# A change to a kernel

A Trainium2 kernel in raw Bass. Each change is traced through the code before it is run; then its result is given, and at the end why.

## The inputs

From the reference program:

~~~python
kernel_name = 'mk_perceiver_d1_seqx_r2_65d08a'
~~~

The reference program's inputs, by name, type and shape:

~~~text
x: float32 [16, 64, 512]
ctx_1024: float32 [16, 1601, 512]
L0_xattn_Wq: float32 [512, 512]
L0_xattn_bq: float32 [512]
L0_xattn_Wk: float32 [512, 512]
L0_xattn_bk: float32 [512]
L0_xattn_Wv: float32 [512, 512]
L0_xattn_bv: float32 [512]
L0_attn_Wq: float32 [64, 512]
L0_attn_Wk: float32 [64, 512]
L0_attn_Wphi: float32 [64]
L0_attn_Wy_w: float32 [512, 512]
L0_attn_Wy_b: float32 [512]
L0_attn_We_w: float32 [512, 64]
L0_attn_We_b: float32 [512]
L0_ffn_gate_weight: float32 [8, 512]
L0_ffn_e_score_correction_bias: float32 [8]
L0_ffn_gate_proj: float32 [8, 256, 512]
L0_ffn_up_proj: float32 [8, 256, 512]
L0_ffn_down_proj: float32 [8, 512, 256]
~~~

## The kernel

This version passes the check below. Parts that the changes do not touch are left out, as marked.

~~~python
from contextlib import ExitStack
import concourse.bass as bass
from concourse import mybir
F32 = mybir.dt.float32
F32R = mybir.dt.float32r
I32 = mybir.dt.int32
ALU = mybir.AluOpType
ACT = mybir.ActivationFunctionType
AX = mybir.AxisListType
ds = bass.ds
LN_EPS = 1e-5
EPS_RHO = 1e-8
ROOT_EPS_RHO = 1e-4
EPS_DEN = 1e-9
EPS_TOPK = 1e-20
P = 128
def perceiver_kernel(nc, x, ctx, ctx_t, wq, bq, wk, bk, wv_t, bv, wqk_t, wphi, wy_t, wy_b, we_t, we_b,
                     gate_t, gate_bias, gu_t, down_t, out):
    B, SQ, D = x.shape
    SK = ctx.shape[1]
    A = wphi.shape[0]
    E, _, I2 = gu_t.shape
    I = I2 // 2
    KD = D // P
    NP = B * SQ // P
    BP = P // SQ
    NCH = 4
    CW = -(-SK // NCH)
    NT = -(-SK // P)
    TAIL = SK - (NT - 1) * P
    GROUPS = [(0, 4), (4, 7), (7, 10), (10, 13)]
    RING = 10
    NC8 = SQ * SQ // 512
    LOW = 8
    POOL_CONSTS = 14
    GATE_CONSTS = POOL_CONSTS + 5
# ... lines 37 to 42 stand in the diff
    LOADS = []
    for lo_tile, hi_tile in STAGE:
        whole_tiles = WHOLE[len(LOADS) > 0]
        for i in range(lo_tile, hi_tile):
            LOADS += [i] * (1 if i - lo_tile < whole_tiles else 2)
    FIRST_B = LOADS.index(STAGE[1][0])
    NGU, NDN = 8, 7
    FAR = 8192.0
    DUMP = 2 * NP * P
    assert (B, SQ, D, A, NT, I) == (16, 64, 512, 64, 13, 256) and BP == 2
    def width(c):
        return min(CW, SK - c * CW)
    x_pairs = x.rearrange("(p b) s d -> p (b s) d", b=BP)
    out_rows = out.rearrange("b s d -> (b s) d").rearrange("(t p) d -> t p d", p=P)
    ctx_flat = ctx.rearrange("b t d -> (b t) d")
    ctx_t_rows = ctx_t.rearrange("b (k p) t -> p (b k) t", p=P)
    n3d = nc.dram_tensor("n3d", [NP * P, D], F32).ap()
    ys = nc.dram_tensor("ys", [DUMP + NTILE * P, D], F32).ap()
    with ExitStack() as stack:
        base = (nc.sbuf_base + 63) // 64 * 64
        cursor = [base]
        def place(name, shape, dt=F32, at=None):
            n = 4
            for s in shape[1:]:
                n *= s
            where = cursor[0] if at is None else at
            if at is None:
                cursor[0] += (n + 31) // 32 * 32
            return nc.alloc_sbuf_tensor_at(name, shape, dt, offset=where)
        def region(nbytes):
            where = cursor[0]
            cursor[0] += nbytes
            return where
        CHUNK = BP * KD * CW * 4
        at_keys = region(NCH * CHUNK)
        keys = place("keys", [P, NCH, BP * KD, CW], at=at_keys)
        gu_raw = [place(f"gu_raw{j}", [P, KD, I2], at=at_keys + 8192 * j) for j in range(2)]
        dn_raw = [place("dn_raw0", [P, I // P, D], at=at_keys + 32768), None,
                  place("dn_raw2", [P, I // P, D], at=at_keys + 36864), None,
                  place("dn_raw4", [P, I // P, D], at=at_keys + 28672)]
        xg = [place(f"xg{j}", [P, D], at=at_keys + 40960 + 2048 * j) for j in range(4)]
        x3t_mid = [place(f"x3t{j}", [P, KD, P], at=at_keys + 24576 + 2048 * (j - 4)) for j in (4, 5)]
        one_hot = place("one_hot", [P, 2, NP, HALF], at=at_keys + 24576)
        plan = {}
        at_plan = [at_keys + 16384]
        for name, n in (("iota_p", HALF), ("grid", 2 * NP * 24), ("spot", 2 * NP * 24), ("slot_m", 2 * NP * E),
                        ("started", 16 * 2 * E), ("over", E * E), ("base_m", 2 * E * E), ("slot_e", NP * E), ("hide", NP * E),
                        ("single", NP * E), ("wanted", len(LOADS) * 2)):
            plan[name] = place(name, [P, n], at=at_plan[0])
            at_plan[0] += (n * 4 + 31) // 32 * 32
        assert at_plan[0] <= at_keys + 24576
        at_plan[0] = at_keys + 40960 + 4 * 2048
        for name, n in (("pos", (NP + 1) * E), ("half_at", 24), ("chunk_at", E + 1), ("dump_at", 2 * NTILE),
                        ("token_id0", 2 * NP), ("token_id1", 2 * NP), ("parts", 2 * E), ("base", 2 * E), ("past", E),
                        ("whole", 1), ("room", 1), ("fit", E), ("used_whole", E), ("used_half", E), ("used", E), ("after", E),
                        ("top", E), ("step", E), ("shift", E), ("slot", 2 * NP), ("slot_i", 2 * NP), ("within", 2 * NP),
                        ("start_of", 2 * NP), ("value", 2 * NP), ("expert_f", 16), ("expert_n", 16)):
            plan[name] = place(name, [P, n], I32 if name in ("slot_i", "within", "expert_n") else F32, at=at_plan[0])
            at_plan[0] += (n * 4 + 31) // 32 * 32
        assert at_plan[0] <= at_keys + NCH * CHUNK
        x1t_lo2 = place("x1t_lo2", [P, KD, 512], F32R, at=at_keys + (NCH - 1) * CHUNK)
        at_vals = region(BP * RING * D * 4)
        vals = place("vals", [P, RING, BP, D], at=at_vals)
        wq_sb = place("wq_sb", [P, KD, D], at=at_vals)
        wk_sb = place("wk_sb", [P, KD, D], at=at_vals + 8192)
        bq_rep = place("bq_rep", [P, KD, P], at=at_vals + 36864)
        bk_rep = place("bk_rep", [P, KD, P], at=at_vals + 32768)
        v_rep = place("v_rep", [P, D], at=at_vals + 34816)
        gu_raw += [place(f"gu_raw{j}", [P, KD, I2], at=at_vals + 8192 * (j - 2)) for j in (2, 3, 4)]
        dn_raw[1] = place("dn_raw1", [P, I // P, D], at=at_vals + 24576)
        dn_raw[3] = place("dn_raw3", [P, I // P, D], at=at_vals + 28672)
        dn_raw.append(place("dn_raw5", [P, I // P, D], at=at_vals + 36864))
        at_proj = region(4 * KD * D * 4)
        wv_hi = place("wv_hi", [P, KD, D], F32R, at=at_proj)
        wv_lo = place("wv_lo", [P, KD, D], F32R, at=at_proj + 8192)
        wv_raw = place("wv_raw", [P, KD, D], F32, at=at_proj + 8192)
        wy_hi = place("wy_hi", [P, KD, D], F32R, at=at_proj + 16384)
        wy_lo = place("wy_lo", [P, KD, D], F32R, at=at_proj + 24576)
        wy_raw = place("wy_raw", [P, KD, D], F32, at=at_proj + 24576)
        dn_raw.append(place("dn_raw6", [P, I // P, D], at=at_proj + 4096))
# ... lines 123 to 180 left out
        sel = place("sel", [P, NC8, P], F32R)
# ... lines 182 to 184 left out
        ex_parts = place("ex_parts", [P, 512], F32R, at=at_exs + 2048)
        sel_f = place("sel_f", [P, NC8, P], at=at_exs)
# ... lines 187 to 208 left out
        last_grid = place("last_grid", [P, 2 * NP, 2], at=at_probs + 4096)
        row_w = place("row_w", [P, 1], at=at_probs + 4096 + 128)
        last_token = place("last_token", [P, 1], at=at_probs + 4096 + 160)
        for name, n in (("choice1", 2 * E), ("grp1", E), ("grank1", E), ("gmask1", E), ("kept1", 2 * E), ("rank1", 2 * E),
                        ("index1", 2 * E), ("higher1", 2), ("s12", 2 * NP), ("wsum", NP), ("winv", NP),
                        ("score_m", 2 * NP * E)):
            small[name] = place(name, [P, n], at=at_late[0])
            at_late[0] += (n * 4 + 31) // 32 * 32
        assert at_late[0] <= late_end, at_late[0] - late_end
        assert cursor[0] <= nc.sbuf_usable_end, cursor[0]
        ps = stack.enter_context(nc.psum_tensor("ps", [P, 8, 512], F32))
        TRA, TRB, OUT, ACC = 4, 5, 6, 7
        def sem(name):
            return stack.enter_context(nc.semaphore(name))
        x_all_in, bias_in = sem("x_all_in"), sem("bias_in")
        wqk_in = [sem(f"wqk_in{k}") for k in range(KD)]
        x_all_in2 = sem("x_all_in2")
        proj_in, small_in = sem("proj_in"), sem("small_in")
        keys_in = [sem(f"keys_in{c}") for c in range(NCH)]
        vals_in = [sem(f"vals_in{g}") for g in range(len(GROUPS))]
        x_in_sem = sem("x_in_sem")
        gu_in = [sem(f"gu_in{j}") for j in range(NGU)]
        dn_in = [sem(f"dn_in{j}") for j in range(NDN)]
        xg_in = [sem(f"xg_in{j}") for j in range(4)]
        n3_out = sem("n3_out")
        o_out = [sem(f"o_out{j}") for j in range(2)]
        got_in = [sem(f"got_in{c}") for c in range(4)]
        plan_const, ids_mm, ids_ok, one_hot_ok, grid_ok, xt_f_ok = (sem("plan_const"), sem("ids_mm"), sem("ids_ok"),
                                                                    sem("one_hot_ok"), sem("grid_ok"), sem("xt_f_ok"))
        out_done = sem("out_done")
        zeros_out, last_ok, row_w_mm = sem("zeros_out"), sem("last_ok"), sem("row_w_mm")
        pool_const, bk_rep_ok, phi_ok, bwe_ok, vec_const = (sem("pool_const"), sem("bk_rep_ok"), sem("phi_ok"),
                                                            sem("bwe_ok"), sem("vec_const"))
        sel_ok = sem("sel_ok")
        m_mm, m_hi_ok, m_lo_ok, vrep_mm, bias_mm, bias_ok = (sem("m_mm"), sem("m_hi_ok"), sem("m_lo_ok"),
                                                             sem("vrep_mm"), sem("bias_mm"), sem("bias_ok"))
        ln1_stat, ln1_sd, ln1_rs, ln1_ok, ln1_tr, ln1_hi, ln1_lo, cq_ok = (
            sem("ln1_stat"), sem("ln1_sd"), sem("ln1_rs"), sem("ln1_ok"), sem("ln1_tr"), sem("ln1_hi"),
            sem("ln1_lo"), sem("cq_ok"))
        q_mm, q_ok = sem("q_mm"), sem("q_ok")
        wsplit_hi, wsplit_lo = sem("wsplit_hi"), sem("wsplit_lo")
        q_ready, xb_ready, scored, max_step, ebias_ok, exp_done = (sem("q_ready"), sem("xb_ready"), sem("scored"),
                                                                   sem("max_step"), sem("ebias_ok"), sem("exp_done"))
        probs_tr, pt_act, pt_dve, pv_done, rinv_step, attended_ok = (sem("probs_tr"), sem("pt_act"), sem("pt_dve"),
                                                                     sem("pv_done"), sem("rinv_step"),
                                                                     sem("attended_ok"))
        o_tr, o_hi, o_lo, vproj, x1_ok, ln2_stat, ln2_sd, ln2_rs, ln2_ok = (
            sem("o_tr"), sem("o_hi"), sem("o_lo"), sem("vproj"), sem("x1_ok"), sem("ln2_stat"), sem("ln2_sd"),
            sem("ln2_rs"), sem("ln2_ok"))
        n_tr, n_f, n_hi, n_lo, qk_mm, qk_ok, vy_mm, vy_ok = (sem("n_tr"), sem("n_f"), sem("n_hi"), sem("n_lo"),
                                                             sem("qk_mm"), sem("qk_ok"), sem("vy_mm"), sem("vy_ok"))
        relu_act = sem("relu_act")
        z_ok, relu_ok, root_ok, s16_mm, s16_max, s16_sub, s16_exp, ex_hi_ok, ex_parts_ok = (
            sem("z_ok"), sem("relu_ok"), sem("root_ok"), sem("s16_mm"), sem("s16_max"),
            sem("s16_sub"), sem("s16_exp"), sem("ex_hi_ok"), sem("ex_parts_ok"))
        ex_tr, ex_t_ok, spread, prod, ew_red, ew_ok, den_mm, den_ok, rden_ok, part_mm, tmp_ok, x2_ok = (
            sem("ex_tr"), sem("ex_t_ok"), sem("spread"), sem("prod"), sem("ew_red"), sem("ew_ok"), sem("den_mm"),
            sem("den_ok"), sem("rden_ok"), sem("part_mm"), sem("tmp_ok"), sem("x2_ok"))
        st3_ok = sem("st3_ok")
        ln3_stat, ln3_sd, ln3_rs, ln3_ok, x3_tr, x3_f = (sem("ln3_stat"), sem("ln3_sd"), sem("ln3_rs"), sem("ln3_ok"),
                                                         sem("x3_tr"), sem("x3_f"))
        logit_mm, score_ok, gate_step, picked_ok, count_mm, counts_ok, expert_ok, w12_ok, restored = (
            sem("logit_mm"), sem("score_ok"), sem("gate_step"), sem("picked_ok"), sem("count_mm"),
            sem("counts_ok"), sem("expert_ok"), sem("w12_ok"), sem("restored"))
        xt_tr, gu_mm, silu_ok, h_ok, h_tr, ht_ok, down_mm, o_ok, y_ok = (
            sem("xt_tr"), sem("gu_mm"), sem("silu_ok"), sem("h_ok"), sem("h_tr"),
            sem("ht_ok"), sem("down_mm"), sem("o_ok"), sem("y_ok"))
        block = stack.enter_context(nc.Block())
        LOOP = 2
        GU, XT, HT, O = 0, 1, 2, 3
        COUNT_BANK = (XT, ACC)
        LOGIT_BANK = (OUT, GU, TRB)
        IDS_BANK = (GU, OUT)
        SPREAD = [0, 1, 2, 3]
        X3_BANK = [ACC, TRB, ACC, TRA, GU, XT, ACC, TRA]
        LATE_SPREAD = [TRA, ACC, OUT, TRB]
        def loads_of(i):
            return [n for n, tile in enumerate(LOADS) if tile == i]
        def last_pair(t):
            return isinstance(t, int) and t == NP - 1
# ... lines 289 to 295 stand in the diff
            return ps[:, X3_BANK[t], :].rearrange("p (k n) -> p k n", k=KD)
        def row(p):
            return rows[:, ds(p * D, D)]
        Y_AT = [t // 2 * 4 + (1, 4)[t % 2] for t in range(NP)]
        def wait_picks(eng, t):
            if t < 4:
                eng.wait_ge(got_in[t], 32)
            else:
                eng.wait_ge(keys_in[t - 4], NP * 16 + 32)
        def wait_apart(eng, semaphore, value):
            if not isinstance(value, int):
                value = eng.snap(value)
            eng.wait_ge(x_all_in, 16)
            eng.wait_ge(semaphore, value)
        def split3(pe, out_ap, left_hi, left_lo, right_hi, right_lo, first, last):
            pe.matmul(out_ap, left_hi, right_hi, start=first, stop=False)
            pe.matmul(out_ap, left_hi, right_lo, start=False, stop=False)
            return pe.matmul(out_ap, left_lo, right_hi, start=False, stop=last)
        @block.sync
        def _(sp):
            half = NP // 2
            x_rows = x_pairs.rearrange("n p d -> p n d")
            for k in range(KD):
                sp.dma_start(wq_sb[:, k, :], wq[k * P:(k + 1) * P, :]).then_inc(wqk_in[k], 16)
            sp.dma_start(rows3[:, 0:half, :], x_rows[:, 0:half, :]).then_inc(x_all_in, 16)
            sp.dma_start(rows3[:, half:, :], x_rows[:, half:, :]).then_inc(x_all_in2, 16)
            def load_keys(p, c):
                if not (isinstance(p, int) and p == 0):
                    sp.wait_ge(scored, p * NCH - NCH + c + 1)
                sp.dma_start(keys[:, c, :, 0:width(c)],
                             ctx_t_rows[:, ds(p * (BP * KD), BP * KD), c * CW:c * CW + width(c)]
                             ).then_inc(keys_in[c], 16)
            def load_vals(p, g):
                lo, hi = GROUPS[g]
                slot = lo % RING
                first = isinstance(p, int) and p == 0
                into = vals_first if first and g == 3 else vals
                if g == 3 and not first:
                    sp.wait_ge(pv_done, p * 4 + 1)
                elif not first:
                    sp.wait_ge(pv_done, p * 4)
                for b in range(BP):
                    full = hi - lo if hi < NT else hi - lo - 1
                    start = (p * BP + b) * SK
                    sp.dma_start(into[:, slot:slot + full, b, :],
                                 ctx_flat[ds(start + lo * P, full * P), :].rearrange("(n p) d -> p n d", p=P)
                                 ).then_inc(vals_in[g], 16)
                    if hi == NT:
                        sp.dma_start(into[0:TAIL, slot + full, b, :],
                                     ctx_flat[ds(start + (NT - 1) * P, TAIL), :]).then_inc(vals_in[g], 16)
            def load_x(p):
                if not (isinstance(p, int) and p == 0):
                    sp.wait_ge(x1_ok, p)
                sp.dma_start(x_in[:], x_pairs[p]).then_inc(x_in_sem, 16)
            load_keys(0, 0)
            load_keys(0, 1)
            sp.dma_start(wv_raw[:], wv_t.rearrange("(k p) n -> p k n", p=P)).then_inc(proj_in, 16)
            sp.dma_start(wy_raw[:], wy_t.rearrange("(k p) n -> p k n", p=P)).then_inc(proj_in, 16)
            load_keys(0, 2)
            sp.wait_ge(vrep_mm, 1)
            sp.wait_ge(bias_mm, 2)
            load_vals(0, 0)
            load_vals(0, 1)
            sp.wait_ge(cq_ok, NP)
            load_vals(0, 2)
            sp.wait_ge(q_mm, 2 * KD)
            load_keys(0, 3)
            load_x(0)
            load_vals(0, 3)
            def pair_loads(p):
                load_keys(p, 0)
                load_keys(p, 1)
                load_keys(p, 2)
                load_keys(p, 3)
                load_x(p)
                for g in range(4):
                    load_vals(p, g)
            with sp.Fori(1, NP - 1) as p:
                pair_loads(p)
            def store_n3(t):
# ... lines 376 to 448 left out
        def _(pool):
# ... lines 450 to 481 left out
            def pair_inputs(p):
                if not (isinstance(p, int) and p == 0):
# ... lines 484 to 528 left out
            pool.wait_ge(ids_ok, 1)
# ... lines 530 to 536 left out
            pool.wait_ge(ids_ok, 2)
# ... lines 538 to 557 left out
        def _(act):
# ... lines 559 to 575 left out
            def root1(h):
                at = slice(4 * h, 4 * h + 4)
# ... lines 578 to 600 left out
            act.copy(sel[:], sel_f[:]).then_inc(sel_ok, 1)
            def exp_scores(p):
                if not (isinstance(p, int) and p == 0):
# ... lines 604 to 606 left out
                if isinstance(p, int) and p == NP - 2:
# ... lines 608 to 680 left out
            def copy_ht(i):
# ... lines 682 to 684 left out
                act.copy(ht[i % 2][:], ps[:, HT, 0:I].rearrange("p (n q) -> p n q", q=P)).then_inc(ht_ok, 1)
# ... lines 686 to 690 left out
            def both(t, cross, pairwise):
                first_gate = isinstance(t, int) and t == NP - 2
# ... lines 693 to 787 left out
        def _(dve):
# ... lines 789 to 807 left out
            def apply1(h):
                at = slice(4 * h, 4 * h + 4)
# ... lines 810 to 819 left out
            def low_x1(t):
                at = slice((t % 4) * P, (t % 4 + 1) * P)
# ... lines 822 to 876 left out
            def row_max(p):
# ... lines 878 to 882 left out
                if not (isinstance(p, int) and p == 0):
# ... lines 884 to 908 left out
            def copy_qk(p):
                dve.wait_ge(qk_mm, p + 1)
                if not (isinstance(p, int) and p == 0):
# ... lines 912 to 961 left out
            def parts_of_ex(p):
                dve.wait_ge(ex_hi_ok, p + 1)
                dve.scalar_tensor_tensor(out=ex_parts[:], in0=ex_hi[:].bitcast(F32), scalar=sm["minus_low"][:, 0:1],
# ... lines 965 to 991 left out
            def products(p, lo, hi):
                for c in range(lo, hi):
                    dve.wait_ge(spread, p * NC8 + c + 1)
                    v = plane[:, c * 512:(c + 1) * 512]
                    dve.scalar_tensor_tensor(out=v, in0=v, scalar=-ROOT_EPS_RHO, in1=ps[:, spread_bank(p, c), :],
                                             op0=ALU.add, op1=ALU.mult).then_inc(prod, 1)
            def sum_products(p, half):
                dve.wait_ge(prod, p * NC8 + (half + 1) * NC8 // 2)
# ... lines 1000 to 1091 left out
                dve.tensor_tensor(sm["after"][:], sm["base"][:, 0:E], sm["parts"][:, 0:E], ALU.add)
# ... lines 1093 to 1147 left out
            def measure_full():
# ... lines 1149 to 1154 left out
                dve.tensor_copy(total, ps[:, COUNT_BANK[0], n:n + E]).then_inc(counts_ok, 1)
                dve.wait_ge(counts_ok, 1)
# ... lines 1157 to 1193 left out
            def plan_rest():
# ... lines 1195 to 1197 left out
                dve.tensor_tensor(sm["pos"][:, NA * E:(NP + 1) * E].rearrange("p (t e) -> p t e", e=E),
                                  ps[:, COUNT_BANK[1], 0:3 * E].rearrange("p (t e) -> p t e", e=E),
                                  sm["shift"][:, :].unsqueeze(1).to_broadcast([P, 3, E]), ALU.add).then_inc(counts_ok, 1)
                dve.wait_ge(counts_ok, 2)
# ... lines 1202 to 1211 left out
            def take_ids(g):
# ... lines 1213 to 1220 left out
                dve.tensor_scalar(token_i[:, lo:hi], row_i[:, lo:hi], NP * P - 1, None, ALU.bitwise_and).then_inc(ids_ok, 1)
# ... lines 1222 to 1238 left out
            def prepare_last():
                dve.wait_ge(w12_ok, 1)
                halves = slice(2 * (NTILE - 1 - STAGE[1][0]), 2 * (NTILE - STAGE[1][0]))
# ... lines 1242 to 1276 left out
            def both(t, pairwise, ending):
                first_gate = isinstance(t, int) and t == NP - 2
# ... lines 1279 to 1324 left out
                if pairwise:
                    products(t - 1, 6, NC8)
# ... lines 1327 to 1382 left out
            products(6, 6, NC8)
# ... lines 1384 to 1399 left out
            products(7, 4, NC8)
# ... lines 1401 to 1435 left out
        def _(pe):
# ... lines 1437 to 1500 left out
            def scores(p, chunks):
                if 0 in chunks:
                    pe.wait_ge(q_ready, p + 1)
                for c in chunks:
                    pe.wait_ge(keys_in[c], p * 16 + 16)
                    if isinstance(p, int) and p == 0:
                        pe.wait_ge(q_ok, c + 1)
                    elif isinstance(p, int) and p == 1:
                        pe.wait_ge(exp_done, c + 1)
                    else:
                        pe.wait_ge(prod, p * NC8 - 2 * NC8 + c + 5)
# ... lines 1512 to 1517 left out
            def first_part(p):
                pe.wait_ge(ex_t_ok, p + 1)
                if last_pair(p):
                    pe.wait_ge(prod, NP * NC8)
                pe.matmul(ps[:, TRB, 0:2], ex_t[:], small["ones"][:], start=True, stop=True).then_inc(den_mm, 1)
                if not (isinstance(p, int) and p == NP - 1):
# ... lines 1524 to 1535 left out
            def pairwise_qk(p):
                pe.wait_ge(n_f, p + 1)
                if isinstance(p, int) and p == NP - 3:
                    pe.wait_ge(x3_f, 2)
                if not (isinstance(p, int) and p == 0):
# ... lines 1541 to 1547 left out
            def values_y(p, lo, hi):
                if lo == 0:
                    pe.wait_ge(n_lo, p + 1)
                    pe.wait_ge(x1_ok, p + 1)
                    if isinstance(p, int) and p == NP - 3:
                        pe.wait_ge(x3_f, 3)
                    if isinstance(p, int) and p == 0:
# ... lines 1555 to 1560 left out
            def turn_probs(p, pairwise, groups=range(4)):
                for g in groups:
                    lo, hi = GROUPS[g]
                    if g < 3:
                        pe.wait_ge(exp_done, p * NCH + -(-hi * P // CW))
                    if g == 0 and not pairwise:
                        pe.wait_ge(q_ok, 2 * KD)
                    if g == 0 and pairwise:
                        pe.wait_ge(n_lo, p)
                    if g == 0 and isinstance(p, int) and p == NP - 2:
                        pe.wait_ge(x3_f, 4)
                    if g == 1 and pairwise:
                        pe.wait_ge(qk_ok, p)
                    if g == 2:
                        pe.wait_ge(pt_dve, p * 2 + 1)
                    if g == 3:
                        pe.wait_ge(pt_act, p * 2 + 1)
                    for n in range(lo, hi):
                        w = P if n < NT - 1 else TAIL
                        ins = pe.transpose(ps[0:w, TRA + g % 2, (n - lo) * P:(n - lo + 1) * P],
                                           probs[:, n * P:n * P + w], ident[:])
                    ins.then_inc(probs_tr, 1)
            def attend(p, g, tiles=None):
                lo, hi = GROUPS[g] if tiles is None else tiles
                if g % 2 == 0:
                    pe.wait_ge(pt_dve, p * 2 + g // 2 + 1)
                else:
                    pe.wait_ge(pt_act, p * 2 + g // 2 + 1)
                if g == 0 and not (isinstance(p, int) and p < 2):
                    pe.wait_ge(tmp_ok, p - 1)
                if g == 0 and isinstance(p, int) and p == NP - 2:
                    pe.wait_ge(score_ok, 1)
                pe.wait_ge(vals_in[g], (p + 1) * (64 if GROUPS[g][1] == NT else 32))
                source = vals_first if g == 3 and isinstance(p, int) and p == 0 else vals
                for n in range(lo, hi):
                    w = P if n < NT - 1 else TAIL
                    for b in range(BP):
                        ins = pe.matmul(ps[b * SQ:(b + 1) * SQ, OUT, :], probs_t[0:w, n, b * SQ:(b + 1) * SQ],
                                        source[0:w, n % RING, b, :], start=(n == 0), stop=(n == NT - 1))
                if hi == GROUPS[g][1]:
                    ins.then_inc(pv_done, 1)
            def turn_attended(p):
                pe.wait_ge(attended_ok, p + 1)
                for k in range(KD):
                    ins = pe.transpose(ps[:, TRA, k * P:(k + 1) * P], norm[:, k * P:(k + 1) * P], ident[:])
                ins.then_inc(o_tr, 1)
            def pairwise_scores(p):
                if isinstance(p, int) and p == 0:
                    pe.wait_ge(phi_ok, 8)
                if not (isinstance(p, int) and p == NP - 1):
                    pe.wait_ge(pt_act, p * 2 + 4)
                for c in range(NC8):
                    if c % 4 == 0:
                        pe.wait_ge(root_ok, p * 2 + c // 4 + 1)
                    j = c % 4
                    ins = pe.matmul(ps[32 * j:32 * j + 32, TRB, :], phi_sel[:, c // 4, :],
                                    plane[:, c * 512:(c + 1) * 512], start=(c < 4), stop=(c >= 4))
                ins.then_inc(s16_mm, 1)
            def project(p):
                pe.wait_ge(o_hi, p + 1)
                if isinstance(p, int) and p == 0:
                    pe.wait_ge(wsplit_lo, 1)
                else:
                    pe.wait_ge(vy_ok, p)
                for k in range(KD):
                    pe.matmul(ps[:, ACC, :], nt_hi[:, k, :], wv_hi[:, k, :], start=(k == 0), stop=False)
                    pe.matmul(ps[:, ACC, :], nt_hi[:, k, :], wv_lo[:, k, :], start=False, stop=False)
                pe.wait_ge(o_lo, p + 1)
                for k in range(KD):
                    ins = pe.matmul(ps[:, ACC, :], nt_lo[:, k, :], wv_hi[:, k, :], start=False, stop=(k == KD - 1))
                ins.then_inc(vproj, 1)
            def turn_ex(p):
                pe.wait_ge(s16_exp, p + 1)
                for m in range(4):
                    ins = pe.transpose(ps[:, TRB, m * P:(m + 1) * P], ex[:, m * P:(m + 1) * P], ident[:])
                ins.then_inc(ex_tr, 1)
            def spread_ex(p, lo, hi):
                if lo == 0:
                    pe.wait_ge(ex_parts_ok, p + 1)
                    if last_pair(p):
                        pe.wait_ge(vy_ok, NP)
                        pe.wait_ge(x2_ok, NP - 1)
                        pe.wait_ge(ex_t_ok, NP)
                    else:
# ... lines 1645 to 1655 stand in the diff
                               4: (exp_done, NP * NCH), 5: (exp_done, NP * NCH), 6: (prod, NP * NC8), 7: (prod, NP * NC8)}[t]
                pe.wait_ge(free, count)
                for k in range(KD):
                    ins = pe.transpose(ps[:, X3_BANK[t], k * P:(k + 1) * P], rows3[:, t, k * P:(k + 1) * P], ident[:])
                ins.then_inc(x3_tr, 1)
            def logits(t):
                g = set_of(t)
                pe.wait_ge(x3_f, t + 1)
                if t == 0:
                    pe.wait_ge(small_in, 16 * 10)
                    pe.wait_ge(tmp_ok, NP - 3)
                if t == 6:
                    pe.wait_ge(den_ok, 2 * NP)
                j = t - SETS[g][0]
                for k in range(KD):
                    ins = pe.matmul(ps[:, LOGIT_BANK[g], j * E:(j + 1) * E], x3t[t][:, k, :],
                                    gate_sb[:, k, :], start=(k == 0), stop=(k == KD - 1))
                ins.then_inc(logit_mm, 1)
            def count(g):
                lo, hi = ((0, NA), (NA, NP))[g]
                T = hi - lo
                picked = small["picked"][:, lo * E:(hi + 1) * E]
                pe.wait_ge(picked_ok, g + 2)
                pe.wait_ge(x3_f, (NA, NP - 1)[g])
                pe.matmul(ps[:, COUNT_BANK[g], 0:(T + 1) * E], lower[:], picked, start=True, stop=False)
                for t in range(T):
                    ins = pe.matmul(ps[:, COUNT_BANK[g], (t + 1) * E:(T + 1) * E].rearrange(
                                        "p (u e) -> p u e", e=E), ones_sq[:],
                                    picked[:, t * E:(t + 1) * E].unsqueeze(1).to_broadcast([P, T - t, E]),
                                    start=False, stop=(t == T - 1))
                ins.then_inc(count_mm, 1)
            def ids(g):
                T = (NA, NP)[g]
                n = 2 * (STAGE[g][1] - STAGE[g][0])
                pe.wait_ge(one_hot_ok, g + 1)
# ... lines 1691 to 1696 stand in the diff
                for t in range(T):
                    for w in range(2):
                        ins = pe.matmul(ps[0:HALF, IDS_BANK[g], 0:n], one_hot[:, w, t, :], grid[:, w * T + t, :],
                                        start=(t == 0 and w == 0), stop=(t == T - 1 and w == 1))
                ins.then_inc(ids_mm, 1)
# ... lines 1702 to 1708 stand in the diff
                    ins = pe.transpose(ps[:, XT, k * P:(k + 1) * P],
                                       xg[i % 4][:, :].rearrange("p (q k) -> p k q", k=KD)[:, k, :], ident[:])
                ins.then_inc(xt_tr, 1)
            def gate_up(i):
                pe.wait_ge(xt_f_ok, i + 1)
                loads = loads_of(i)
                for n in loads:
                    pe.wait_ge(gu_in[n % NGU], 16 * (n // NGU + 1))
                if i:
                    pe.wait_ge(h_ok, i)
                else:
                    pe.wait_ge(ids_ok, 1)
                rows_each = P // len(loads)
                for k in range(KD):
                    for j, n in enumerate(loads):
                        at = slice(j * rows_each, (j + 1) * rows_each)
                        ins = pe.matmul(ps[at, GU, :], xt_f[i % 2][:, k, at], gu_raw[n % NGU][:, k, :], start=(k == 0),
                                        stop=(k == KD - 1))
                ins.then_inc(gu_mm, 1)
            def turn_h(i):
                pe.wait_ge(h_ok, i + 1)
                if i:
                    pe.wait_ge(ht_ok, i)
                else:
                    pe.wait_ge(prod, NP * NC8 - NC8)
                for n in range(2):
                    ins = pe.transpose(ps[:, HT, n * P:(n + 1) * P],
                                       h_sb[:, :].rearrange("p (q n) -> p n q", n=2)[:, n, :], ident[:])
                ins.then_inc(h_tr, 1)
            def down(i):
                pe.wait_ge(ht_ok, i + 1)
                loads = loads_of(i)
                for n in loads:
                    pe.wait_ge(dn_in[n % NDN], 16 * (n // NDN + 1))
                if i:
                    pe.wait_ge(o_ok, i)
                rows_each = P // len(loads)
                for k in range(I // P):
                    for j, n in enumerate(loads):
                        at = slice(j * rows_each, (j + 1) * rows_each)
                        ins = pe.matmul(ps[at, O, :], ht[i % 2][:, k, at], dn_raw[n % NDN][:, k, :], start=(k == 0),
                                        stop=(k == I // P - 1))
                ins.then_inc(down_mm, 1)
            def both(t, pairwise, ending):
                first_gate = isinstance(t, int) and t == NP - 2
                scores(t, (0, 1))
                scores(t, (2,))
                if ending:
                    second_part(t - 2)
                if pairwise:
                    norm_t(t - 1)
                if first_gate:
                    turn_x3(0)
                    turn_x3(1)
                scores(t, (3,))
                if first_gate:
                    turn_x3(2)
                if pairwise:
                    pairwise_qk(t - 1)
                if first_gate:
                    turn_x3(3)
                    logits(0)
                    logits(1)
                    logits(2)
                    logits(3)
                if pairwise:
                    values_y(t - 1, 0, 3)
                turn_probs(t, pairwise, (0, 1))
                if pairwise:
                    values_y(t - 1, 3, 4)
                turn_probs(t, pairwise, (2, 3))
                attend(t, 0)
                attend(t, 1)
                if pairwise:
                    pairwise_scores(t - 1)
                attend(t, 2)
                if pairwise:
                    turn_ex(t - 1)
                attend(t, 3, (GROUPS[3][0], GROUPS[3][0] + 1))
                if pairwise:
                    spread_ex(t - 1, 0, 4)
                attend(t, 3, (GROUPS[3][0] + 1, NT))
                if pairwise:
                    spread_ex(t - 1, 4, NC8)
                turn_attended(t)
                if pairwise:
                    first_part(t - 1)
                project(t)
            both(0, False, False)
            both(1, True, False)
            with pe.Fori(LOOP, NP - 2) as t:
                both(t, True, True)
            both(NP - 2, True, True)
            scores(7, (0, 1))
            second_part(5)
            scores(7, (2,))
            norm_t(6)
            scores(7, (3,))
            pairwise_qk(6)
            values_y(6, 0, KD)
            turn_probs(7, True, (0, 1))
            turn_x3(4)
            turn_x3(5)
            turn_probs(7, True, (2, 3))
            logits(4)
            logits(5)
            attend(7, 0)
            attend(7, 1)
            count(0)
            pairwise_scores(6)
# ... lines 1819 to 1836 stand in the diff
            turn_h(0)
            gate_up(1)
            second_part(6)
            turn_x(2)
            down(0)
            pairwise_scores(7)
            turn_h(1)
            gate_up(2)
            turn_ex(7)
            spread_ex(7, 0, 4)
            turn_x(3)
            down(1)
            spread_ex(7, 4, NC8)
            turn_h(2)
            gate_up(3)
            turn_x(4)
            down(2)
            first_part(7)
            turn_x3(6)
            second_part(7)
            turn_h(3)
            gate_up(4)
            turn_x3(7)
            logits(6)
            logits(7)
            turn_x(5)
            down(3)
            turn_h(4)
            gate_up(5)
            count(1)
            turn_x(6)
            down(4)
            turn_h(5)
            gate_up(6)
            ids(1)
            turn_x(7)
            down(5)
            turn_h(6)
            gate_up(7)
            down(6)
            turn_h(7)
            turn_x(8)
            down(7)
            def weights_of_rows():
                pe.wait_ge(last_ok, 1)
                n = 2 * NP
                for j in range(n):
                    ins = pe.matmul(ps[0:HALF, TRA, 0:2], one_hot[:, j // NP, j % NP, :], last_grid[:, j, :],
                                    start=(j == 0), stop=(j == n - 1))
                ins.then_inc(row_w_mm, 1)
            def sum_last(t):
                if t == 0:
                    pe.wait_ge(o_ok, NTILE)
                    pe.wait_ge(w12_ok, 1 + NP)
                whole = t % 2
                ins = pe.matmul(ps[:, t, :], hit[:, t * P:(t + 1) * P], o_sb[(NTILE - 1) % 2][:], start=True, stop=bool(whole))
                if not whole:
                    at = slice(t // 2 * P, (t // 2 + 1) * P)
                    wait_picks(pe, t)
                    pe.matmul(ps[:, t, :], vy[:, at], got[0][:, t, :], start=False, stop=False)
                    ins = pe.matmul(ps[:, t, :], we2[:, at], got[1][:, t, :], start=False, stop=True)
                ins.then_inc(down_mm, 1)
            for i in range(8, NTILE):
                gate_up(i)
                if i + 1 < NTILE:
                    turn_x(i + 1)
                if 8 < i < NTILE - 1:
                    down(i - 1)
                turn_h(i)
                if i == 12:
                    weights_of_rows()
                if i == NTILE - 2:
                    down(i)
            down(NTILE - 1)
            for t in range(NP):
                sum_last(t)
def kernel(**inputs):
    import numpy as np
    import concourse.bacc as bacc
    from concourse.bass_utils import run_bass_kernel_spmd
# ... lines 1917 to 1947 left out
~~~

## The check

Each version is built for the chip and then run in the instruction-level simulator with its race detector on. The run must end, and the outputs must be finite and agree with the reference within bounds. A version can fail by a data race, a semaphore race, a deadlock, NaN or inf, wrong values, a read of memory that it has not written, or a refusal by the build. The simulator fills memory that was never written with NaN and refuses most reads of bytes that still belong to an earlier tile.

## Change 1, to the kernel above

~~~diff
--- before.py
+++ after.py
@@ -37,6 +37,7 @@
     SETS = ((0, 4), (4, 6), (6, 8))
     NA = 6
     HALF = P // 2
+    STRIP = P // 4
     STAGE = ((0, 8), (8, 20))
     WHOLE = (5, 8)
     NTILE = STAGE[1][1]
@@ -289,7 +290,7 @@
         def spread_bank(p, c):
             if last_pair(p):
                 return LATE_SPREAD[c % 4]
-            return HT + c % 2 if isinstance(p, int) and p == NP - 2 else SPREAD[c % 4]
+            return SPREAD[c % 4]
         def set_of(t):
             return [lo <= t < hi for lo, hi in SETS].index(True)
         def x3_bank(t):
@@ -1645,11 +1646,16 @@
                         pe.wait_ge(exp_done, p * NCH + 2 * NCH)
                 if isinstance(p, int) and p == 0:
                     pe.wait_ge(sel_ok, 1)
-                back = 2 if isinstance(p, int) and p == NP - 2 else 4
+                if isinstance(p, int) and p == NP - 2:
+                    pe.wait_ge(counts_ok, 1)
+                    if lo >= 4:
+                        pe.wait_ge(ids_ok, 1)
                 for c in range(lo, hi):
-                    if c >= back:
-                        pe.wait_ge(prod, p * NC8 + c - back + 1)
-                    pe.matmul(ps[:, spread_bank(p, c), :], sel[:, c, :], ex_parts[:], start=True, stop=True).then_inc(spread, 1)
+                    if c >= 4:
+                        pe.wait_ge(prod, p * NC8 + c - 4 + 1)
+                    strip = slice(c % 4 * STRIP, (c % 4 + 1) * STRIP)
+                    pe.matmul(ps[:, spread_bank(p, c), :], sel[strip, c, :], ex_parts[strip, :], start=True, stop=True
+                              ).then_inc(spread, 1)
             def turn_x3(t):
                 pe.wait_ge(ln3_ok, t + 1)
                 free, count = {0: (x1_ok, NP - 2), 1: (den_ok, 2 * NP - 6), 2: (x3_f, 1), 3: (n_lo, NP - 2),
@@ -1691,6 +1697,7 @@
                 pe.wait_ge(grid_ok, g + 1)
                 if g == 0:
                     pe.wait_ge(score_ok, 2)
+                    pe.wait_ge(prod, (NP - 2) * NC8 + 1)
                 else:
                     pe.wait_ge(tmp_ok, NP)
                 grid = small["grid"][:, 0:2 * T * n].rearrange("p (n i) -> p n i", i=n)
@@ -1702,7 +1709,7 @@
             def turn_x(i):
                 pe.wait_ge(xg_in[i % 4], 16 * (i // 4 + 1))
                 if i == 0:
-                    pe.wait_ge(counts_ok, 1)
+                    pe.wait_ge(prod, (NP - 2) * NC8 + 6)
                 else:
                     pe.wait_ge(xt_f_ok, i)
                 for k in range(KD):
@@ -1819,18 +1826,16 @@
             attend(7, 2)
             turn_ex(6)
             attend(7, 3, (GROUPS[3][0], GROUPS[3][0] + 1))
-            spread_ex(6, 0, 2)
+            spread_ex(6, 0, 4)
             attend(7, 3, (GROUPS[3][0] + 1, NT))
             turn_attended(7)
             project(7)
-            spread_ex(6, 2, 4)
             ids(0)
             norm_t(7)
             first_part(6)
             pairwise_qk(7)
-            spread_ex(6, 4, 6)
+            spread_ex(6, 4, NC8)
             values_y(7, 0, KD)
-            spread_ex(6, 6, NC8)
             turn_x(0)
             gate_up(0)
             turn_x(1)
~~~

### Trace

1. The diff, in order.
 - `STRIP = P // 4` = 32 is new.
 - `spread_bank` for p = 6 becomes `SPREAD[c % 4]`, banks 0–3, where it was `HT + c % 2`, banks 2 and 3.
 - `spread_ex` for p = 6 gains `counts_ok` ≥ 1, and `ids_ok` ≥ 1 when lo ≥ 4. Reuse distance becomes 4 for all pairs. Operands shrink to `sel[strip, c, :]` and `ex_parts[strip, :]` for every pair.
 - `ids(0)` gains `prod` ≥ 49.
 - `turn_x(0)` waits for `prod` ≥ 54 in place of `counts_ok` ≥ 1.
 - The tail emits `spread_ex(6, 0, 4)` before `turn_attended(7)` and `spread_ex(6, 4, NC8)` before `values_y(7, ...)`.

2. Does a 32-row contraction keep the sum? `pairwise_scores` writes chunk c to `ps[32 * j:32 * j + 32, TRB, :]` with j = c % 4, and `phi_sel[:, c // 4, :]` puts chunks j and j+4 into one strip. `parts_of_ex` is a lane-wise VectorE operation, so `ex_parts` keeps that partition layout. For c = 0 the data lie on partitions 0–31, for c = 3 on 96–127, for c = 7 again on 96–127. The other strips hold other chunks, so a selector that gave right answers over 128 rows needs zero weights there. The construction of `sel` is left out, but the layout leaves only rows of strip c % 4 useful. The finite sum is kept.

3. Are the operands legal? Both are float32r in SBUF, start on the same partition (0, 32, 64 or 96) and span 32. The output is [128, 512] fp32, one 2 KiB bank. The Trainium skill's TensorE page names exactly these starts as row tiles and describes K = 32 with N = 512. It does not separately say that float32r is barred from this.

4. The skill's PSUM page warns that different row tiles must not write one bank at the same time. For c = 0..3 the row tiles are 0, 1, 2, 3 and the banks 0, 1, 2, 3, or 4, 7, 6, 5 for the last pair, all distinct. Chunk c+4 returns to the same row tile and bank, after `prod`. Full-height neighbours such as `ids(0)` occupy every row group, so they share the array rows with any strip; moreover `ids(0)` waits for the product that read bank 0. The row-tile question closes.

5. Bank 0 for p = 6. Users before: scores of pair 7, `turn_x3(4)`, `logits(4)` and `logits(5)`. Spread c = 0 waits for `exp_done` = 6·4 + 8 = 32, every exponential through pair 7. `logits` waited for `x3_f` up to 6, which frees the transpose data. The logit reader is covered through `count(0)`: it needs `picked_ok` ≥ 2, picks of tiles 0–5 made from those scores, and `counts_ok` ≥ 1 follows `count_mm`. Bank 0 is then free for c = 0.

6. Next on bank 0: `ids(0)` waits for `prod` ≥ (8−2)·8 + 1 = 49, product c = 0 of pair 6. Spread c = 4 needs `prod` ≥ 48 + 4 − 4 + 1 = 49 and `ids_ok` ≥ 1, incremented by VectorE at the end of `take_ids(0)`. `gate_up(0)` comes behind `turn_x(0)` on the tensor queue, whose wait for 54 includes product c = 4 (53). All three handovers are ordered.

7. Bank 1: the counts of `count(0)` sit there. Spread c = 1 waits for `counts_ok` ≥ 1, attached to the copy of `total` from `COUNT_BANK[0]`. Is there a later read of that bank? Lines 1157–1193 are left out, so this cannot be checked; the old `turn_x(0)` used the same count as its named bank release, but had further delay through `xg_in`. The printed reads show none after it. Spread c = 5 waits for `prod` ≥ 50; `turn_x(0)` waits for 54, product c = 5. Closed on the printed lines.

8. Banks 2 and 3: scores of pair 7 are covered by `exp_done` 32. Chunks 2 and 3 now need no product wait since each bank is new to this pair. Chunks 6 and 7 wait for 51 and 52. `turn_h(0)` waits for `prod` ≥ 8·8 − 8 = 56, so bank 2 is drained; `down(0)` follows it and takes bank 3. Both close.

9. Could the work between the two calls touch banks 0–3? `project(7)` writes ACC, `turn_attended(7)` TRA, `first_part(6)` TRB and OUT. `norm_t` and `pairwise_qk` are partly left out, yet inside `both` they run while scores occupy banks 0–3, so a use of those banks would already conflict there. `products` calls the same `spread_bank`, so reader and writer agree.

10. Deadlock: spread c = 0 now needs VectorE to finish the copy of `total` in `measure_full` before `products(6, 0, ..)`. `count(0)` is issued well ahead on the tensor queue, before `pairwise_scores(6)`, so its producer does not depend on spread. Spread c = 4 needs `take_ids(0)` before VectorE blocks on spread 53. If VectorE issued product c = 4 ahead of `take_ids(0)`, PE and VectorE would wait on each other. The call order in lines 1327–1399 is left out; only `products(6, 6, NC8)` is printed, and its place relative to `take_ids(0)` is unknown. The printed tensor order has `ids(0)` before chunk 4 in both versions, which fits an early `take_ids(0)`. No cycle is established.

11. Semaphores: `prod`, `counts_ok` and `ids_ok` printed increments all come from VectorE in queue order, each wait is a threshold, and no clear is added. Dropping `counts_ok` from `turn_x(0)` loses nothing, as the tensor queue met it in `spread_ex(6, 0, 4)`.

12. Weighing: no printed line gives a failure. The riskiest new access is spread c = 4 on bank 0 after `ids(0)`, closed by `pe.wait_ge(ids_ok, 1)`; the remaining risk is the unseen VectorE order, which could turn that wait into a hang, and after that a late count read in bank 1. The forecast is a pass.

Verdict before the run: it passes the check (chance of passing: 69 in 100).

### Result

The version passed the check. It also gave the right result on a Trainium2 chip.

## Why change 1 passed

A near version failed with a data race:

~~~text
PsumBankConflict: PSUM bank conflict (core 0): PE WRITE(ps) and the earlier DVE READ(ps) both use PSUM bank 1, partitions 0-31, and nothing orders them: the earlier instruction is DVE instruction #582 and engine PE is only synchronized with DVE instructions through #576.
[cut]
~~~

From that version to this one:

~~~diff
--- before.py
+++ after.py
@@ -1710,5 +1710,5 @@
                 pe.wait_ge(xg_in[i % 4], 16 * (i // 4 + 1))
                 if i == 0:
-                    pe.wait_ge(counts_ok, 1)
+                    pe.wait_ge(prod, (NP - 2) * NC8 + 6)
                 else:
                     pe.wait_ge(xt_f_ok, i)
~~~

The easiest place to break is `turn_x(0)`, which transposes into `XT`, bank 1. In the passing kernel, pair 6 spread into `HT + c % 2`, banks 2 and 3, so `counts_ok` ≥ 1 was enough to release bank 1. The change moves pair 6 to `SPREAD[c % 4]`, so chunks 1 and 5 use bank 1 and the vector engine reads them in `products`.

The near version kept `pe.wait_ge(counts_ok, 1)`. By then the tensor queue's last `prod` wait in `spread_ex(6, 4, NC8)` is chunk 7's: 48 + 7 − 4 + 1 = 52, which covers only products 0 to 3. Product 5 makes `prod` 54. The message fits: a PE write against a DVE read in bank 1, PE synchronized only through #576, the read being #582. Likely #582 is product 5; the message does not name the Python call.

`pe.wait_ge(prod, (NP - 2) * NC8 + 6)` asks for 54 and closes it. The rule comes from the message and from the Trainium skill's PSUM page: a tensor-engine write and a vector-engine read of one bank and quadrant must be ordered, because the hardware does not arbitrate. The near version on a chip: not run.

The trace in hindsight. Step 7 decided it: it put chunk 5 in bank 1 and closed `turn_x(0)` with 54, the very wait whose absence failed the near version. The recounted values 49, 50, 51, 52, 53, 54 and 56 agree with the code. One detail of step 9 is wrong: `norm_t` does not run while scores occupy all of banks 0–3, because `both` issues `norm_t(t - 1)` before `scores(t, (3,))`, so that argument does not cover the bank of score chunk 3. The other steps hold on the printed lines. Step 12 ranked chunk 4 in bank 0 as riskiest; no run tests that wait alone, while the near run shows bank 1 breaking.

Step 2 inferred zero weights in `sel`, step 7 left later readers of the count bank open, step 9 inferred the banks of partly omitted helpers, and step 10 did not see the vector order. The pass answers the hang of step 10 and the values of step 2. It reports no conflict from a late count read, and the chip's right result agrees for that run.

To carry over. When a change moves a pair's PSUM outputs into banks that a later phase reuses, recount whether that phase's first write waits for the last read there: a wait that released the bank's former user need not cover the new one.
